# Reordering of the software-pipelined attention stage across the tensor, scalar and vector engines at the boundary between the two batches

A Trainium2 kernel in raw Bass, reviewed for correctness before it was run.

## The reference

~~~python
import numpy as np
import jax
import jax.numpy as jnp
def _softmax(x, axis=-1):
    return jax.nn.softmax(x, axis=axis)
def _gelu(x):
    return jax.nn.gelu(x, approximate=True)
def _silu(x):
    return jax.nn.silu(x)
def _sigmoid(x):
    return jax.nn.sigmoid(x)
def _layernorm(x, axis=-1, eps=1e-05):
    m = jnp.mean(x, axis=axis, keepdims=True)
    v = jnp.var(x, axis=axis, keepdims=True)
    return (x - m) / jnp.sqrt(v + eps)
def _scatter_add(tgt, idx, src, axis=0):
    return tgt.at[idx].add(src)
def _segment_sum(src, seg, n):
    return jax.ops.segment_sum(src, seg, n)
kernel_name = 'mk_xattn_ffn_d1_seqx_r8_42361f'
def setup_inputs(seed: int=0):
    np.random.seed(seed)
    _w = jnp.asarray
    def _rec_inputs():
        import jax
        import jax.numpy as jnp
        _rk = jax.random.key(seed)
        x = 7.22e-05 + 1 * jax.random.normal(jax.random.fold_in(_rk, 1), (2, 512, 128), jnp.float32)
        _lenS = 512 - jax.random.randint(jax.random.fold_in(_rk, 7), (2,), 0, max(1, 512 // 4) + 1, jnp.int32)
        _lenS2 = 32 - jax.random.randint(jax.random.fold_in(_rk, 8), (2,), 0, max(1, 32 // 4) + 1, jnp.int32)
        _ctx_1024P = jax.random.normal(jax.random.fold_in(_rk, 11), (2, 16, 128), jnp.float32)
        _ctx_1024c = jax.random.dirichlet(jax.random.fold_in(_rk, 511), 0.3 * jnp.ones((16,), jnp.float32), (2, 32))
        _ctx_1024t = jnp.einsum('bsk,bkd->bsd', _ctx_1024c, _ctx_1024P)
        _ctx_1024t = _ctx_1024t * jax.lax.rsqrt(jnp.mean(jnp.square(_ctx_1024t)) + 1e-12) * 0.953939
        ctx_1024 = 4.13588e-05 + 0.999923 * (_ctx_1024t + 0.3 * jax.random.normal(jax.random.fold_in(_rk, 611), (2, 32, 128), jnp.float32))
        _validS = jnp.arange(512)[None, :] < _lenS[:, None]
        _validS2 = jnp.arange(32)[None, :] < _lenS2[:, None]
        _causal = jnp.tril(jnp.ones((512, 512), dtype=bool))
        mask_BxS2_ik0 = jnp.where(jnp.broadcast_to(_validS2[:, :], (2, 32)), 0, 1).astype(jnp.int32)
        return (x, ctx_1024, mask_BxS2_ik0)
    x, ctx_1024, mask_BxS2_ik0 = _rec_inputs()
    def _L0_xattn_setup():
        import jax, jax.numpy as jnp
        import numpy as np
        EMB_DIM = 128
        NUM_HEADS = 16
        HEAD_DIM = EMB_DIM // NUM_HEADS
        B, S_Q, S_KV = (4, 256, 256)
        key = jax.random.key(seed)
        ks = jax.random.split(key, 12)
        s = EMB_DIM ** (-0.5)
        inp = {'q': jax.random.normal(ks[0], (B, S_Q, EMB_DIM), jnp.float32), 'k': jax.random.normal(ks[1], (B, S_KV, EMB_DIM), jnp.float32), 'v': jax.random.normal(ks[2], (B, S_KV, EMB_DIM), jnp.float32), 'mask': jax.random.randint(ks[3], (B, S_KV), 0, 2, jnp.int32), 'Wq': jax.random.normal(ks[4], (EMB_DIM, EMB_DIM), jnp.float32) * s, 'bq': jnp.zeros((EMB_DIM,), jnp.float32), 'Wk': jax.random.normal(ks[5], (EMB_DIM, EMB_DIM), jnp.float32) * s, 'bk': jnp.zeros((EMB_DIM,), jnp.float32), 'Wv': jax.random.normal(ks[6], (EMB_DIM, EMB_DIM), jnp.float32) * s, 'bv': jnp.zeros((EMB_DIM,), jnp.float32), 'Wo': jax.random.normal(ks[7], (EMB_DIM, EMB_DIM), jnp.float32) * s, 'bo': jnp.zeros((EMB_DIM,), jnp.float32)}
        return inp
    _L0_xattn_all = _L0_xattn_setup()
    _L0_xattn_in = {k: v for k, v in _L0_xattn_all.items() if k in ('Wq', 'bq', 'Wk', 'bk', 'Wv', 'bv', 'Wo', 'bo')}
    del _L0_xattn_all
    def _L0_ffn_setup():
        import jax, jax.numpy as jnp
        import numpy as np
        D_MODEL = 128
        D_FF = 512
        N_EXPERTS = 8
        TOP_K = 2
        def _ffn(x, w1, b1, w2, b2):
            h = jax.nn.gelu(x @ w1.T + b1)
            return h @ w2.T + b2
        key = jax.random.key(seed)
        ks = jax.random.split(key, 12)
        s = 0.02
        x = jax.random.normal(ks[0], (4, 256, D_MODEL), dtype=jnp.float32)
        shared_w1 = jax.random.normal(ks[1], (D_FF, D_MODEL), dtype=jnp.float32) * s
        shared_b1 = jnp.zeros((D_FF,), dtype=jnp.float32)
        shared_w2 = jax.random.normal(ks[2], (D_MODEL, D_FF), dtype=jnp.float32) * s
        shared_b2 = jnp.zeros((D_MODEL,), dtype=jnp.float32)
        router_w = jax.random.normal(ks[3], (N_EXPERTS, D_MODEL), dtype=jnp.float32) * s
        router_b = jnp.zeros((N_EXPERTS,), dtype=jnp.float32)
        spec_w1 = jax.random.normal(ks[4], (N_EXPERTS, D_FF, D_MODEL), dtype=jnp.float32) * s
        spec_b1 = jnp.zeros((N_EXPERTS, D_FF), dtype=jnp.float32)
        spec_w2 = jax.random.normal(ks[5], (N_EXPERTS, D_MODEL, D_FF), dtype=jnp.float32) * s
        spec_b2 = jnp.zeros((N_EXPERTS, D_MODEL), dtype=jnp.float32)
        return dict(x=x, shared_w1=shared_w1, shared_b1=shared_b1, shared_w2=shared_w2, shared_b2=shared_b2, router_w=router_w, router_b=router_b, spec_w1=spec_w1, spec_b1=spec_b1, spec_w2=spec_w2, spec_b2=spec_b2)
    _L0_ffn_all = _L0_ffn_setup()
    _L0_ffn_in = {k: v for k, v in _L0_ffn_all.items() if k in ('shared_w1', 'shared_b1', 'shared_w2', 'shared_b2', 'router_w', 'router_b', 'spec_w1', 'spec_b1', 'spec_w2', 'spec_b2')}
    del _L0_ffn_all
    return {'x': x, 'ctx_1024': ctx_1024, 'mask_BxS2_ik0': mask_BxS2_ik0, 'L0_xattn_Wq': _L0_xattn_in['Wq'], 'L0_xattn_bq': _L0_xattn_in['bq'], 'L0_xattn_Wk': _L0_xattn_in['Wk'], 'L0_xattn_bk': _L0_xattn_in['bk'], 'L0_xattn_Wv': _L0_xattn_in['Wv'], 'L0_xattn_bv': _L0_xattn_in['bv'], 'L0_xattn_Wo': _L0_xattn_in['Wo'], 'L0_xattn_bo': _L0_xattn_in['bo'], 'L0_ffn_shared_w1': _L0_ffn_in['shared_w1'], 'L0_ffn_shared_b1': _L0_ffn_in['shared_b1'], 'L0_ffn_shared_w2': _L0_ffn_in['shared_w2'], 'L0_ffn_shared_b2': _L0_ffn_in['shared_b2'], 'L0_ffn_router_w': _L0_ffn_in['router_w'], 'L0_ffn_router_b': _L0_ffn_in['router_b'], 'L0_ffn_spec_w1': _L0_ffn_in['spec_w1'], 'L0_ffn_spec_b1': _L0_ffn_in['spec_b1'], 'L0_ffn_spec_w2': _L0_ffn_in['spec_w2'], 'L0_ffn_spec_b2': _L0_ffn_in['spec_b2']}
def reference(x, ctx_1024, mask_BxS2_ik0, L0_xattn_Wq, L0_xattn_bq, L0_xattn_Wk, L0_xattn_bk, L0_xattn_Wv, L0_xattn_bv, L0_xattn_Wo, L0_xattn_bo, L0_ffn_shared_w1, L0_ffn_shared_b1, L0_ffn_shared_w2, L0_ffn_shared_b2, L0_ffn_router_w, L0_ffn_router_b, L0_ffn_spec_w1, L0_ffn_spec_b1, L0_ffn_spec_w2, L0_ffn_spec_b2):
    import jax
    import jax.numpy as jnp
    def _L0_xattn_ref(q, k, v, mask, Wq, bq, Wk, bk, Wv, bv, Wo, bo):
        import jax, jax.numpy as jnp
        import numpy as np
        EMB_DIM = 128
        NUM_HEADS = 16
        HEAD_DIM = EMB_DIM // NUM_HEADS
        B, S_Q, S_KV = (4, 256, 256)
        Bsz, Sq, E = q.shape
        Skv = k.shape[1]
        H, D = (NUM_HEADS, HEAD_DIM)
        scale = D ** (-0.5)
        qh = (q @ Wq.T + bq).reshape(Bsz, Sq, H, D).transpose(0, 2, 1, 3)
        kh = (k @ Wk.T + bk).reshape(Bsz, Skv, H, D).transpose(0, 2, 1, 3)
        vh = (v @ Wv.T + bv).reshape(Bsz, Skv, H, D).transpose(0, 2, 1, 3)
        attn = jnp.einsum('bhqd,bhkd->bhqk', qh, kh) * scale
        valid = mask != 0
        all_invalid = ~jnp.any(valid, axis=-1, keepdims=True)
        safe = valid | all_invalid
        attn = jnp.where(safe[:, None, None, :], attn, -jnp.inf)
        attn = jax.nn.softmax(attn, axis=-1)
        attn = jnp.where(all_invalid.reshape(Bsz, 1, 1, 1), 0.0, attn)
        out = jnp.einsum('bhqk,bhkd->bhqd', attn, vh)
        out = out.transpose(0, 2, 1, 3).reshape(Bsz, Sq, E)
        return out @ Wo.T + bo
    def _L0_ffn_ref(x, shared_w1, shared_b1, shared_w2, shared_b2, router_w, router_b, spec_w1, spec_b1, spec_w2, spec_b2):
        import jax, jax.numpy as jnp
        import numpy as np
        D_MODEL = 128
        D_FF = 512
        N_EXPERTS = 8
        TOP_K = 2
        def _ffn(x, w1, b1, w2, b2):
            h = jax.nn.gelu(x @ w1.T + b1)
            return h @ w2.T + b2
        B, T, D = x.shape
        xf = x.reshape(-1, D)
        U = xf.shape[0]
        logits = xf @ router_w.T + router_b
        routing = jax.nn.softmax(logits, axis=-1)
        sel_w, sel_idx = jax.lax.top_k(routing, TOP_K)
        sel_w = sel_w / sel_w.sum(axis=-1, keepdims=True)
        comb = jnp.zeros_like(routing).at[jnp.arange(U)[:, None], sel_idx].set(sel_w)
        shared_out = _ffn(xf, shared_w1, shared_b1, shared_w2, shared_b2)
        def body(acc, params):
            w1, b1, w2, b2, we = params
            return (acc + we[:, None] * _ffn(xf, w1, b1, w2, b2), None)
        acc0 = jnp.zeros_like(shared_out)
        acc, _ = jax.lax.scan(body, acc0, (spec_w1, spec_b1, spec_w2, spec_b2, comb.T))
        return (shared_out + acc).reshape(B, T, D)
    x = x + _L0_xattn_ref(_layernorm(x, axis=-1), ctx_1024, ctx_1024, mask_BxS2_ik0, L0_xattn_Wq, L0_xattn_bq, L0_xattn_Wk, L0_xattn_bk, L0_xattn_Wv, L0_xattn_bv, L0_xattn_Wo, L0_xattn_bo)
    x = x + _L0_ffn_ref(_layernorm(x, axis=-1), L0_ffn_shared_w1, L0_ffn_shared_b1, L0_ffn_shared_w2, L0_ffn_shared_b2, L0_ffn_router_w, L0_ffn_router_b, L0_ffn_spec_w1, L0_ffn_spec_b1, L0_ffn_spec_w2, L0_ffn_spec_b2)
    return x
_drawn_inputs = setup_inputs
def setup_inputs(seed=0):
    import zlib
    import numpy as np
    out = dict(_drawn_inputs(seed))
    spreads = {'L0_xattn_bq': (0.0, 0.358),
     'L0_xattn_bk': (0.0, 0.8),
     'L0_xattn_bv': (0.0, 0.1),
     'L0_xattn_bo': (0.0, 0.1),
     'L0_ffn_shared_b1': (0.0, 0.416),
     'L0_ffn_shared_b2': (0.0, 0.1),
     'L0_ffn_router_b': (0.0, 0.1),
     'L0_ffn_spec_b1': (0.0, 0.541),
     'L0_ffn_spec_b2': (0.0, 0.1)}
    factors = {}
    for name, (base, spread) in spreads.items():
        noise = np.random.default_rng([zlib.crc32(name.encode()), seed]).standard_normal(out[name].shape)
        drawn = base * np.exp(spread * noise) if base else spread * noise
        out[name] = jnp.asarray(drawn.astype(out[name].dtype))
    for name, factor in factors.items():
        out[name] = (out[name] * factor).astype(out[name].dtype)
    return out
~~~

## The kernel before

This version passed the check below.

Parts that the change does not touch are left out, as marked.

~~~python
from contextlib import ExitStack
import concourse.bass as bass
from concourse import mybir
ALU = mybir.AluOpType
ACT = mybir.ActivationFunctionType
F32 = mybir.dt.float32
F32R = mybir.dt.float32r
I32 = mybir.dt.int32
U32 = mybir.dt.uint32
AX_X = mybir.AxisListType.X
P = 128
HEADS, HD = 16, 8
NEG = -1e30
EPS = 1e-5
C_WK, C_WV, C_WQ, C_WO = 0, P, 2 * P, 3 * P
C_CTX = 4 * P
HALF = 3
PLAIN = 1
def xattn_moe_kernel(nc, x, params, rows, mask, experts, out):
    B, S, D = x.shape
    KEYS = mask.shape[1] // B
    HK = HEADS * KEYS
    T = S // P
    NT = B * T
    NE = experts.shape[0]
    R = NE - 1
    F = experts.shape[2] // 2
    FC = F // P
    HC = HK // P
    HG = P // KEYS
    VC = HG * (HD + 1)
    SCALE = float(HD) ** -0.5
    C_CTX4 = C_CTX + B * KEYS
    C_BQ = C_CTX4 + B * P
    C_BK = C_BQ + 1
    C_WR = C_BQ + 2
    C_B1 = C_WR + R
    C_B2 = C_B1 + NE * FC
    R_BO, R_BR, R_BV = 0, P, P + R
    LAST = NE - 1
    assert params.shape[1] == C_B2 + NE and S == 512 and D == P and HK == 512
    assert B == 2 and HALF % 2 == 1 and (LAST - HALF - 1) % 2 == 0
    combt_dram = nc.dram_tensor("combt_scratch", [R, B, S], F32, kind="Internal").ap()
    def slot(e):
        return e % 2 if e else 2
    with ExitStack() as ctx:
        def sb(name, shape, dt=F32):
            return ctx.enter_context(nc.sbuf_tensor(name, shape, dt))
        def sem(name):
            return ctx.enter_context(nc.semaphore(name))
# ... lines 51 to 60 left out
        xb = sb("xb", [P, B, T, P])
        x2 = sb("x2", [P, B, T, P])
        xn = sb("xn", [P, B, T, P])
        stats = sb("stats", [P, T, 6])
# ... lines 65 to 116 left out
        ps = [ctx.enter_context(nc.psum_tensor(f"ps{i}", [P, 1024], F32)) for i in range(4)]
        def bank(i):
            return ps[i // 2][:, 512 * (i % 2):512 * (i % 2) + 512]
        QP = ((0, (0, 1), 5, 1), (0, (2, 3), 0, 2), (1, (0, 1, 2, 3), 0, 1))
        SB = (3, 4)
        TB = 5
        NP = ((0, (0, 1), 0), (0, (2, 3), 1), (1, (0, 1, 2, 3), 4))
        NORMED = (2, 3)
        MB = (6, 7, 2)
        O_, OT_, Y_ = slice(0, HC * VC), slice(256, 384), slice(384, 512)
        DB = (2, 3, 2, 6, 7, 5)
        BB = ((2, 3), (6, 7))
# ... lines 129 to 138 left out
        groupany_ready, vb_ready, vaug_ready = sem("groupany_ready"), sem("vb_ready"), sem("vaug_ready")
        wr_hi_ready, wr_ready = sem("wr_hi_ready"), sem("wr_ready")
        st_done = [sem(f"ln{k}_stats") for k in range(2)]
        mv_done = [sem(f"ln{k}_meanvar") for k in range(2)]
        ve_done = [sem(f"ln{k}_vareps") for k in range(2)]
        rs_done = [sem(f"ln{k}_rstd") for k in range(2)]
        xn_done = [sem(f"ln{k}_normed") for k in range(2)]
        tr_done = [sem(f"ln{k}_transposed") for k in range(2)]
        xt0_done, q_psum, qhi_done, qlo_done = sem("xt0_done"), sem("q_psum"), sem("qhi_done"), sem("qlo_done")
        xhi_done, xlo_done = sem("xhi_done"), sem("xlo_done")
        scores_done, max_done, shift_done, exp_done = (
            sem("scores_done"), sem("max_done"), sem("shift_done"), sem("exp_done"))
        ptr_done, probt_done, o_done, recip_done, on_done, ot_done, ont_done, y_done, x2_done = (
            sem("ptr_done"), sem("probt_done"), sem("o_done"), sem("recip_done"), sem("on_done"),
            sem("ot_done"), sem("ont_done"), sem("y_done"), sem("x2_done"))
        logit_psum, loghi_ready, logit_ready, top_ready, idx_ready, idxf_ready = (
            sem("logit_psum"), sem("loghi_ready"), sem("logit_ready"), sem("top_ready"), sem("idx_ready"),
            sem("idxf_ready"))
        gap_ready, tanh_ready, w12_ready = sem("gap_ready"), sem("tanh_ready"), sem("w12_ready")
        hot_ready, hotw_ready, comb_ready = sem("hot_ready"), sem("hotw_ready"), sem("comb_ready")
        combt_psum, combt_ready = sem("combt_psum"), sem("combt_ready")
        combt_stored = [sem(f"combt_stored{b}") for b in range(B)]
        half_comb_in = {(e, b): sem(f"half_comb_in{e}_{b}") for e in range(1, HALF) for b in range(B)}
        comb_in = [sem(f"comb_in{s}") for s in range(2)]
        w_in = [sem(f"w_in{s}") for s in range(3)]
        whi_done = [sem(f"w{n + 1}hi_done") for n in range(2)]
        wlo_done = [sem(f"w{n + 1}lo_done") for n in range(2)]
        b1_ready = sem("b1_ready")
        up_done, gelu_done, hhi_done, hlo_done, down_done = (
            sem("up_done"), sem("gelu_done"), sem("hhi_done"), sem("hlo_done"), sem("down_done"))
        acc_init, scaled_done, acc_done = sem("acc_init"), sem("scaled_done"), sem("acc_done")
        last_down, lastt_done, acct_done, base_done = (
            sem("last_down"), sem("lastt_done"), sem("acct_done"), sem("base_done"))
        back_done, fin_done, out_stored = sem("back_done"), sem("fin_done"), sem("out_stored")
        def columns(n, parts=QP):
            return slice(parts[n][1][0] * P, (parts[n][1][-1] + 1) * P)
        HALVE = (slice(0, S // 2), slice(S // 2, S))
        def unit(e):
            return e + HALF
        def hidden_bank(u, f):
            if (u, f) == (0, 2):
                return bank(SB[0])
            return bank(f if u == 2 * HALF - 1 else f % 2)
        def scaled_after(e, b):
            return 2 * (HALF - 1) + 2 * (e - HALF) + b + 1
        HALVES = [(e, b) for b in range(B) for e in range(HALF)]
        SCALED = {(e, b): b * (HALF - 1) + e for e, b in HALVES}
        block = ctx.enter_context(nc.Block())
        @block.sync
        def _(sp):
            sp.dma_start(xin[:, 0], x[0].rearrange("(p t) d -> p t d", t=T)).then_inc(x_in[0], 16)
            sp.dma_start(xin[:, 1], x[1].rearrange("(p t) d -> p t d", t=T)).then_inc(x_in[1], 16)
            def load_weights(e, s):
                sp.dma_start(wst[:, s], experts[e]).then_inc(w_in[s], 16)
            def load_comb(e, s):
                sp.dma_start(combb[:, s], combt_dram[e - 1].partition_broadcast(P)).then_inc(comb_in[s], 16)
            for e in range(HALF):
                load_weights(e, slot(e))
            sp.dma_start(par[:, C_B1:C_B2 + NE], params[:, C_B1:C_B2 + NE]).then_inc(biases_in, 16)
            for b in range(B):
                if b == 1:
                    for e in (HALF, HALF + 1):
                        sp.wait_ge(wlo_done[1], e - 1)
                        if PLAIN > e - 2:
                            sp.wait_ge(down_done, FC * (e - 1))
                        load_weights(e, e % 2)
                sp.wait_ge(combt_ready, b + 1)
                sp.dma_start(combt_dram[:, b], combt[:, b]).then_inc(combt_stored[b], 16)
                sp.wait_ge(combt_stored[b], 16)
                for e in range(1, HALF):
                    sp.dma_start(combb[:, e % 2, b],
                                 combt_dram[e - 1, b:b + 1].partition_broadcast(P)).then_inc(half_comb_in[e, b], 16)
            sp.wait_ge(scaled_done, SCALED[HALF - 2, 1])
            load_comb(HALF, 1)
            with sp.Fori(0, (LAST - HALF - 1) // 2) as i:
                e = i * 2 + HALF
                for j in range(2):
                    sp.wait_ge(wlo_done[1], e + j + 1)
                    load_weights(e + j + 2, 1 - j)
                    sp.wait_ge(scaled_done, scaled_after(e + j - 1, 1))
                    load_comb(e + j + 1, j)
            for b in range(B):
                sp.wait_ge(fin_done, T * (b + 1))
                sp.dma_start(out[b].rearrange("(p t) d -> p t d", t=T), fin[:, b]).then_inc(out_stored, 16)
            sp.wait_ge(out_stored, 16 * B)
        @block.gpsimd
        def _(pool):
# ... lines 226 to 291 left out
            for e, b in HALVES:
# ... lines 293 to 296 left out
                if e:
                    accumulate(b, SCALED[e, b], SCALED[e, b] - 1 if e > 1 else None)
                if (e, b) == (HALF - 2, B - 1):
                    split_w_lo(HALF, 1, 1)
# ... lines 301 to 312 left out
        def _(act):
# ... lines 314 to 316 left out
            def copy_xt0(n):
                b, tiles, norm_bank, _ = QP[n]
                act.wait_ge(tr_done[0], n + 1)
                act.activation(xt0[:, b, columns(n)], bank(norm_bank)[:, columns(n)], ACT.Copy).then_inc(xt0_done, 1)
            def q_high(n):
                b, tiles, _, q_bank = QP[n]
                act.wait_ge(q_psum, n + 1)
                act.activation(q_hi[:, b, columns(n)], bank(q_bank)[:, columns(n)], ACT.Identity,
# ... lines 325 to 332 left out
            def copy_probt(i):
# ... lines 334 to 336 left out
                act.activation(probt[:, i % 2], bank(TB), ACT.Copy).then_inc(probt_done, 1)
            def copy_ont(i):
                act.wait_ge(ot_done, i + 1)
                if i >= 2:
                    act.wait_ge(y_done, i - 1)
                act.activation(ont[:, i % 2], bank(MB[i % 3])[:, OT_], ACT.Copy).then_inc(ont_done, 1)
            def xt_high(n):
                b, tiles, norm_bank = NP[n]
                act.wait_ge(tr_done[1], n + 1)
                act.activation(xt_hi[:, b, columns(n, NP)], bank(norm_bank)[:, columns(n, NP)],
                               ACT.Copy).then_inc(xhi_done, 1)
            def router_tanh(b):
                act.wait_ge(gap_ready, b + 1)
                act.activation(tanhgap[:, b], gap[:, b], ACT.Tanh, scale=0.5).then_inc(tanh_ready, 1)
            def copy_combt(b):
                act.wait_ge(combt_psum, b + 1)
                act.activation(combt[:, b], bank(TB)[0:R], ACT.Copy).then_inc(combt_ready, 1)
            def gelu_half(u, f):
                e, b = HALVES[u]
                src = hidden_bank(u, f)
                b1 = par[:, C_B1 + e * FC + f:C_B1 + e * FC + f + 1]
                dst = slice(b * S, (b + 1) * S)
                act.wait_ge(up_done, FC * u + f + 1)
                if 0 < u <= PLAIN:
                    act.wait_ge(down_done, FC * (u - 1) + f + 1)
                if u > PLAIN:
                    act.wait_ge(hlo_done, FC * (u - 1 - PLAIN) + f + 1)
                act.activation(h_full[:, f, dst], src, ACT.Gelu_apprx_tanh, bias=b1).then_inc(gelu_done, 1)
                if u >= PLAIN:
                    if u > PLAIN:
                        act.wait_ge(down_done, FC * (u - 1) + f + 1)
                    act.activation(h_hi[:, f, dst], src, ACT.Gelu_apprx_tanh, bias=b1).then_inc(hhi_done, 1)
            def take_b1(e, s):
                act.activation(b1cur[:, s], par[:, bass.ds(C_B1 + e * FC, FC)], ACT.Copy).then_inc(b1_ready, 1)
            def gelu(e, s, f):
                src = ps[f % 2][:]
                b1 = b1cur[:, s, f:f + 1]
                act.wait_ge(b1_ready, e - HALF + 1)
                act.wait_ge(up_done, FC * unit(e) + f + 1)
                act.wait_ge(hlo_done, FC * (unit(e) - 1 - PLAIN) + f + 1)
                act.activation(h_full[:, f], src, ACT.Gelu_apprx_tanh, bias=b1).then_inc(gelu_done, 1)
                act.wait_ge(down_done, FC * (unit(e) - 1) + f + 1)
                act.activation(h_hi[:, f], src, ACT.Gelu_apprx_tanh, bias=b1).then_inc(hhi_done, 1)
            copy_xt0(0)
            copy_xt0(1)
            q_high(0)
            q_high(1)
            def attention_step(s):
                if 3 <= s < NT + 3:
                    copy_ont(s - 3)
                if 1 <= s <= NT:
                    copy_probt(s - 1)
                if s == 2:
                    q_high(2)
                if s < NT:
                    exp(s)
                if s == 1:
                    copy_xt0(2)
            for s in range(T + 4):
                attention_step(s)
                if s < HALF:
                    split_first_hi(s, 0)
                elif s < 2 * HALF:
                    split_first_hi(s - HALF, 1)
            xt_high(0)
            xt_high(1)
            copy_ont(T + 1)
            copy_probt(NT - 1)
            act.wait_ge(neghalf_ready, 1)
            act.activation(gelu_warm[:], neghalf[:], ACT.Gelu_apprx_tanh)
            act.wait_ge(biases_in, 16)
            for u in range(2 * HALF):
                for f in range(FC):
                    if (u, f) == (0, 1):
                        attention_step(T + 5)
                    gelu_half(u, f)
                    if (u, f) == (0, 2):
                        attention_step(T + 6)
                    if (u, f) == (0, 3):
                        router_tanh(0)
                    if (u, f) == (1, 0):
                        copy_combt(0)
                    if (u, f) == (1, 2):
                        xt_high(2)
                    if (u, f) == (2, 2):
                        router_tanh(1)
                    if (u, f) == (3, 2):
                        copy_combt(1)
            take_b1(HALF, 1)
            for f in range(FC):
                gelu(HALF, 1, f)
            take_b1(HALF + 1, 0)
            with act.Fori(0, (LAST - HALF - 1) // 2) as i:
                e = i * 2 + HALF
                for j in range(2):
                    for f in range(FC):
                        gelu(e + j + 1, j, f)
                    take_b1(e + j + 2, 1 - j)
            for f in range(FC):
                gelu(LAST, 0, f)
            for b in range(B):
                act.wait_ge(last_down, b + 1)
                for h in range(2):
                    act.activation(lastt[:, b, HALVE[h]], bank(4 + b)[:, HALVE[h]], ACT.Identity,
                                   bias=par[:, C_B2 + LAST:C_B2 + LAST + 1]).then_inc(lastt_done, 1)
        @block.vector
        def _(dve):
            dve.memset(ones_r[:].bitcast(F32), 1.0).then_inc(ones_ready, 1)
            def tile_stats(k, b, t, src):
                dve.bn_stats(stats[:, t], src[:, b, t]).then_inc(st_done[k], 1)
            def tile_meanvar(k, b, t):
                dve.wait_ge(st_done[k], T * b + t + 1)
                dve.bn_aggr(mv[:, k, b, t], stats[:, t]).then_inc(mv_done[k], 1)
            def var_eps(k, b):
                dve.wait_ge(mv_done[k], T * (b + 1))
                dve.tensor_scalar(vareps[:, k, b], mv[:, k, b, :, 1], EPS, None, ALU.add).then_inc(ve_done[k], 1)
# ... lines 453 to 457 left out
            def heads(ap):
                return ap.rearrange("p (h k) -> p h k", h=HEADS)
            def q_low(n):
                b, tiles, _, q_bank = QP[n]
                dve.wait_ge(qhi_done, n + 1)
                dve.scalar_tensor_tensor(out=q_lo[:, b, columns(n)], in0=bank(q_bank)[:, columns(n)],
                                         scalar=par[:, C_BQ:C_BQ + 1], in1=q_hi[:, b, columns(n)].bitcast(F32),
                                         op0=ALU.add, op1=ALU.subtract).then_inc(qlo_done, 1)
            def shift(i):
# ... lines 467 to 472 left out
                dve.tensor_tensor(heads(probs[:, i % T]), sc,
                                  rowmax[:, i % 2].unsqueeze(2).broadcast_to([P, HEADS, KEYS]),
                                  ALU.subtract).then_inc(shift_done, 1)
            def normalise(i):
                o = bank(MB[i % 3])[:, O_].rearrange("p (h c) -> p h c", h=HEADS)
                dve.wait_ge(o_done, i + 1)
# ... lines 479 to 482 left out
                dve.tensor_tensor(on[:, i % 2].rearrange("p (h d) -> p h d", h=HEADS), o[:, :, 0:HD],
                                  rrow[:, i % 2].unsqueeze(2).broadcast_to([P, HEADS, HD]),
                                  ALU.mult).then_inc(on_done, 1)
            def residual(i):
                dve.wait_ge(y_done, i + 1)
                dve.wait_ge(xb_ready, i // T + 1)
                dve.tensor_tensor(x2[:, i // T, i % T], bank(MB[i % 3])[:, Y_], xb[:, i // T, i % T],
                                  ALU.add).then_inc(x2_done, 1)
            def xt_low(n):
                b, tiles, norm_bank = NP[n]
                dve.wait_ge(xhi_done, n + 1)
                dve.tensor_tensor(xt_lo[:, b, columns(n, NP)], bank(norm_bank)[:, columns(n, NP)],
                                  xt_hi[:, b, columns(n, NP)].bitcast(F32), ALU.subtract).then_inc(xlo_done, 1)
            def split_w_hi(e, s, n):
                part = slice(n * F, (n + 1) * F)
                dve.wait_ge(w_in[s], e * 8 + (8 if s == 1 else 0))
                dve.wait_ge((up_done, down_done)[n], FC * (e + 2))
                dve.tensor_copy(w_hi[s][:, part], wst[:, s, part]).then_inc(whi_done[n], 1)
# ... lines 501 to 534 left out
            for t in range(T):
                tile_stats(0, 0, t, xin)
            for t in range(T):
                tile_meanvar(0, 0, t)
            var_eps(0, 0)
            dve.wait_ge(k_psum, 1)
            dve.tensor_scalar(k_full[:], bank(MB[1])[:, 0:B * KEYS], par[:, C_BK:C_BK + 1], SCALE,
                              ALU.add, ALU.mult).then_inc(k_ready, 1)
            dve.wait_ge(k_ready, 1)
            dve.tensor_copy(k_hi[:].bitcast(F32R), k_full[:]).then_inc(khi_ready, 1)
            dve.wait_ge(khi_ready, 1)
            dve.tensor_tensor(k_lo[:], k_full[:], k_hi[:], ALU.subtract).then_inc(klo_ready, 1)
            norm(0, 0, xin)
            dve.wait_ge(x_in[1], 16)
            for t in range(T):
                tile_stats(0, 1, t, xin)
            for t in range(T):
                tile_meanvar(0, 1, t)
            var_eps(0, 1)
            dve.wait_ge(mask_in, 16)
            dve.tensor_scalar(isvalid[:], maskb[:], 0.0, None, ALU.not_equal).then_inc(valid_ready, 1)
            dve.wait_ge(valid_ready, 1)
            dve.tensor_reduce(anyvalid[:], isvalid[:].rearrange("p (b k) -> p b k", b=B), AX_X,
                              ALU.max).then_inc(any_ready, 1)
            q_low(0)
            q_low(1)
            dve.wait_ge(v_psum, 1)
            dve.wait_ge(rows_in, 16)
            dve.tensor_tensor(vb[:], bank(MB[0])[:, 0:B * P].rearrange("p (b d) -> p b d", b=B),
                              rowb[:, R_BV:R_BV + P].unsqueeze(1).broadcast_to([P, B, P]), ALU.add).then_inc(vb_ready, 1)
            dve.wait_ge(groupmask_ready, 3)
            dve.wait_ge(any_ready, 1)
            dve.tensor_tensor(groupany[:], groupmask[:].unsqueeze(1).broadcast_to([P, B, HG]),
                              anyvalid[:].unsqueeze(2).broadcast_to([P, B, HG]), ALU.mult).then_inc(groupany_ready, 1)
            dve.tensor_copy(vaug[:, :, :, :, HD].rearrange("p b c g -> p (b c) g"),
                            groupmask[:].unsqueeze(1).broadcast_to([P, B * HC, HG])).then_inc(vaug_ready, 1)
            dve.wait_ge(vb_ready, 1)
            dve.wait_ge(groupany_ready, 1)
            for b in range(B):
                dve.tensor_tensor(vaug[:, b, :, :, 0:HD],
                                  vb[:, b].rearrange("p (c h d) -> p c h d", c=HC, h=HG),
                                  groupany[:, b].unsqueeze(1).unsqueeze(3).broadcast_to([P, HC, HG, HD]),
                                  ALU.mult).then_inc(vaug_ready, 1)
            def attention_step(s):
                if s >= 4:
                    b, t = divmod(s - 4, T)
                    dve.wait_ge(x2_done, s - 3)
                    tile_stats(1, b, t, x2)
                    if t == T - 1:
                        tile_meanvar(1, b, t)
                        var_eps(1, b)
                if s < NT:
                    shift(s)
                if s == 2:
                    q_low(2)
                if s >= 4 and t < T - 1:
                    tile_meanvar(1, b, t)
                if s == T + 3:
                    norm(1, 0, x2)
                if 2 <= s < NT + 2:
                    normalise(s - 2)
                if 3 <= s < NT + 3:
                    residual(s - 3)
            for s in range(T + 5):
                attention_step(s)
                if s == 0:
                    norm(0, 1, xin)
                if s == T + 3:
                    xt_low(0)
                    xt_low(1)
                if s == 1:
                    dve.tensor_copy(wr2[:, 0:R], par[:, C_WR:C_WR + R]).then_inc(wr_hi_ready, 1)
                    dve.wait_ge(wr_hi_ready, 1)
                    dve.tensor_tensor(wr2[:, R:2 * R], par[:, C_WR:C_WR + R], wr2[:, 0:R].bitcast(F32),
                                      ALU.subtract).then_inc(wr_ready, 1)
            attention_step(T + 5)
            route_top(0)
            attention_step(T + 6)
            attention_step(T + 7)
            route_weights(0)
            norm(1, 1, x2)
            dve.wait_ge(biases_in, 16)
            def start_sum(b, u):
                dve.wait_ge(down_done, FC * (u + 1))
                dve.tensor_scalar(acc[:, b], bank(DB[u]), par[:, C_B2:C_B2 + 1], None,
                                  ALU.add).then_inc(acc_init, 1)
            def weigh_half(u):
                e, b = HALVES[u]
                dve.wait_ge(down_done, FC * (u + 1))
                dve.wait_ge(half_comb_in[e, b], 16)
                if e > 1:
                    dve.wait_ge(acc_done, SCALED[e, b] - 1)
                dve.scalar_tensor_tensor(out=scaled[:, b], in0=bank(DB[u]), scalar=par[:, C_B2 + e:C_B2 + e + 1],
                                         in1=combb[:, e % 2, b], op0=ALU.add, op1=ALU.mult).then_inc(scaled_done, 1)
            def h_low_half(u, f):
                dst = slice(HALVES[u][1] * S, (HALVES[u][1] + 1) * S)
                dve.wait_ge(gelu_done, FC * u + f + 1)
                dve.wait_ge(hhi_done, FC * (u - PLAIN) + f + 1)
                dve.tensor_tensor(h_lo[:, f, dst], h_full[:, f, dst], h_hi[:, f, dst].bitcast(F32),
                                  ALU.subtract).then_inc(hlo_done, 1)
            for u in range(PLAIN, 2 * HALF):
                for f in range(FC):
                    if f == FC - 1 and u > 0:
                        if HALVES[u - 1][0]:
                            weigh_half(u - 1)
                        else:
                            start_sum(HALVES[u - 1][1], u - 1)
                    h_low_half(u, f)
# ... lines 643 to 655 left out
            def weigh(e, s):
                b2 = par[:, bass.ds(C_B2 + e, 1)]
                dve.wait_ge(down_done, FC * (unit(e) + 1))
                dve.wait_ge(comb_in[s], e * 8 - (8 if s == 1 else 16))
                for b in range(B):
                    dve.wait_ge(acc_done, scaled_after(e - 1, b))
# ... lines 662 to 684 left out
            for b in range(B):
                dve.wait_ge(acct_done, b + 1)
                dve.tensor_tensor(base[:, b].rearrange("p t d -> p (t d)"), bank(b),
                                  x2[:, b].rearrange("p t d -> p (t d)"), ALU.add).then_inc(base_done, 1)
            for b in range(B):
                dve.wait_ge(base_done, b + 1)
# ... lines 691 to 696 left out
        def _(pe):
# ... lines 698 to 700 left out
            def transpose_first(n):
                b, tiles, norm_bank, _ = QP[n]
                if n == 2:
                    pe.wait_ge(xt0_done, 2)
                for t in tiles:
                    pe.wait_ge(xn_done[0], T * b + t + 1)
                    mm = pe.transpose(bank(norm_bank)[:, t * P:(t + 1) * P], xn[:, b, t], ident[:])
                mm.then_inc(tr_done[0], 1)
            def project_q(n):
                b, tiles, _, q_bank = QP[n]
                pe.wait_ge(xt0_done, n + 1)
                if n == 2:
# ... lines 713 to 715 left out
            def transpose_second(n):
                b, tiles, norm_bank = NP[n]
                for t in tiles:
                    pe.wait_ge(xn_done[1], T * b + t + 1)
                    mm = pe.transpose(bank(norm_bank)[:, t * P:(t + 1) * P], xn[:, b, t], ident[:])
                mm.then_inc(tr_done[1], 1)
            def scores(i):
                b, t = divmod(i, T)
                for n, (part_b, tiles, _, _) in enumerate(QP):
                    if (b, t) == (part_b, tiles[0]):
                        pe.wait_ge(qlo_done, n + 1)
                if t == 0:
# ... lines 728 to 745 left out
            def attend(i):
# ... lines 747 to 751 left out
                if i > 2:
                    pe.wait_ge(x2_done, i - 2)
                for c in range(HC):
                    mm = pe.matmul(bank(MB[i % 3])[:, c * VC:(c + 1) * VC], probt[:, i % 2, c * P:(c + 1) * P],
                                   vaug[:, i // T, c].rearrange("p h c -> p (h c)"), start=True, stop=True)
                mm.then_inc(o_done, 1)
            def transpose_on(i):
                pe.wait_ge(on_done, i + 1)
                pe.transpose(bank(MB[i % 3])[:, OT_], on[:, i % 2], ident[:]).then_inc(ot_done, 1)
            def project_out(i):
                pe.wait_ge(ont_done, i + 1)
                pe.matmul(bank(MB[i % 3])[:, Y_], ont[:, i % 2], par[:, C_WO:C_WO + P],
                          start=True, stop=True).then_inc(y_done, 1)
            def router(b):
                pe.wait_ge(xlo_done, NORMED[b])
                pe.wait_ge(probt_done, NT)
                for t in range(T):
                    o = bank(TB)[:, t * 2 * R:(t + 1) * 2 * R]
# ... lines 770 to 777 left out
            def up_half(u, f):
# ... lines 779 to 783 left out
                if (u, f) == (0, 2):
                    pe.wait_ge(shift_done, NT - 1)
                elif n > 0 and n <= FC * PLAIN:
                    pe.wait_ge(gelu_done, n)
                elif n > 0:
                    pe.wait_ge(hhi_done, n - FC * PLAIN)
                if u == 2 * HALF - 1 and f == 2:
                    pe.wait_ge(scaled_done, SCALED[HALVES[2]])
                wh, wl = (w[slot(e)][:, f * P:(f + 1) * P] for w in (w_hi, w_lo))
# ... lines 793 to 796 left out
            def down_half(u, f):
                e, b = HALVES[u]
                o = bank(DB[u])
                if f == 0:
                    if u == 0:
                        pe.wait_ge(x2_done, NT - 2)
                    if u == 1:
                        pe.wait_ge(shift_done, NT)
                    if u == 2:
                        pe.wait_ge(acc_init, 1)
                    if u == 3:
                        pe.wait_ge(x2_done, NT - 1)
                    if u == 4:
                        pe.wait_ge(x2_done, NT)
                    if u == 5:
                        pe.wait_ge(combt_ready, B)
# ... lines 813 to 815 left out
                if u < PLAIN:
                    pe.wait_ge(gelu_done, FC * u + f + 1)
                    pe.matmul(o, wst[:, slot(e), w2], h_full[:, f, dst], start=first,
                              stop=last).then_inc(down_done, 1)
                else:
                    pe.wait_ge(wlo_done[1], e + 1)
                    pe.wait_ge(hlo_done, FC * (u - PLAIN) + f + 1)
# ... lines 823 to 828 left out
                    pe.wait_ge(wlo_done[0], e + 1)
                pe.wait_ge(hhi_done, FC * (unit(e) - PLAIN) + (f - 1))
                wh, wl = (w[s][:, f * P:(f + 1) * P] for w in (w_hi, w_lo))
                for b in range(B):
                    o = ps[f % 2][:, b * S:(b + 1) * S]
                    pe.matmul(o, wl, xt_hi[:, b], start=True, stop=False)
                    pe.matmul(o, wh, xt_lo[:, b], start=False, stop=False)
                    mm = pe.matmul(o, wh, xt_hi[:, b], start=False, stop=True)
                mm.then_inc(up_done, 1)
            def down(e, s, f):
                if f == 0:
                    pe.wait_ge(scaled_done, scaled_after(e - 2, 1))
                    pe.wait_ge(wlo_done[1], e + 1)
                pe.wait_ge(hlo_done, FC * (unit(e) - PLAIN) + f + 1)
                wh, wl = (w[s][:, F + f * P:F + (f + 1) * P] for w in (w_hi, w_lo))
                for b in range(B):
                    o = ps[2 + s][:, b * S:(b + 1) * S]
                    hh, hl = (h[:, f, b * S:(b + 1) * S] for h in (h_hi, h_lo))
                    pe.matmul(o, wl, hh, start=(f == 0), stop=False)
                    pe.matmul(o, wh, hl, start=False, stop=False)
                    mm = pe.matmul(o, wh, hh, start=False, stop=(f == FC - 1))
                mm.then_inc(down_done, 1)
            pe.wait_ge(ident_ready, 2)
            keep_clock(13, SB[0])
            pe.wait_ge(params_in, 16)
            pe.matmul(bank(MB[1])[:, 0:B * KEYS], par[:, C_WK:C_WK + P],
                      par[:, C_CTX:C_CTX + B * KEYS], start=True, stop=True).then_inc(k_psum, 1)
            for b in range(B):
                mm = pe.matmul(bank(MB[0])[:, b * P:(b + 1) * P], par[:, C_CTX4 + b * P:C_CTX4 + (b + 1) * P],
                               par[:, C_WV:C_WV + P], start=True, stop=True)
            mm.then_inc(v_psum, 1)
            keep_clock(2, SB[0])
            transpose_first(0)
            transpose_first(1)
            keep_clock(2, SB[0])
            project_q(0)
            project_q(1)
            keep_clock(3, SB[0])
            pe.wait_ge(ones_ready, 1)
            scores(0)
            def attention_step(s):
                if s + 1 < NT:
                    scores(s + 1)
                if 3 <= s < NT + 3:
                    project_out(s - 3)
                if 1 <= s <= NT:
                    attend(s - 1)
                if s == T + 3:
                    keep_clock(5, QP[0][3])
                    transpose_second(0)
                    transpose_second(1)
                if 2 <= s < NT + 2:
                    transpose_on(s - 2)
                if s == 0:
                    keep_clock(10, TB)
                if s < NT:
                    transpose_probs(s)
            for s in range(T + 4):
                attention_step(s)
                if s == 0:
                    transpose_first(2)
                if s == 1:
                    project_q(2)
            project_out(T + 1)
            up_half(0, 0)
            attend(NT - 1)
            transpose_on(T + 2)
            up_half(0, 1)
            up_half(0, 2)
            attention_step(T + 5)
            up_half(0, 3)
            pe.wait_ge(wr_ready, 1)
            router(0)
            attention_step(T + 6)
            for u in range(1, 2 * HALF):
                for f in range(FC):
                    if (u, f) == (1, 3):
                        pe.wait_ge(shift_done, NT)
                        transpose_second(2)
                    if (u, f) == (2, 1):
                        pe.wait_ge(combt_ready, 1)
                        router(1)
                    if (u, f) == (3, 3):
                        transpose_comb(1)
                    if u == 1:
                        down_half(u - 1, f)
                    if (u, f) == (1, 2):
                        transpose_comb(0)
                    up_half(u, f)
                    if u > 1:
                        down_half(u - 1, f)
            for f in range(FC):
                up(HALF, 1, f)
                down_half(2 * HALF - 1, f)
            pe.wait_ge(scaled_done, SCALED[HALF - 2, 1])
# ... lines 924 to 932 left out
            def down_last(f, b):
# ... lines 934 to 937 left out
                pe.matmul(bank(4 + b), w_hi[0][:, w2], hl, start=False, stop=False)
                return pe.matmul(bank(4 + b), w_hi[0][:, w2], hh, start=False, stop=(f == FC - 1))
            def transpose_acc(b):
                pe.wait_ge(hhi_done, FC * (unit(LAST) + 1 - PLAIN))
# ... lines 942 to 967 left out
_OUT = (2, 512, 128)
def kernel(**inputs):
# ... lines 970 to 985 left out
    arrays = {
        "x": x,
        "params": np.concatenate([
            a[n + "Wk"].T, a[n + "Wv"].T, a[n + "Wq"].T, a[n + "Wo"].T, ctx.reshape(batches * keys, width).T,
            np.tile(ctx, (1, width // keys, 1)).reshape(batches * width, width).T,
# ... lines 991 to 998 left out
    for name, value in arrays.items():
        value = np.ascontiguousarray(value)
        feeds[f"in_{name}"] = value
        args.append(nc.dram_tensor(f"in_{name}", value.shape, mybir.dt.from_np(value.dtype),
                                   kind="ExternalInput").ap())
    args.append(nc.dram_tensor("out", _OUT, F32, kind="ExternalOutput").ap())
    xattn_moe_kernel(nc, *args)
    r = run_bass_kernel_spmd(nc, [feeds], core_ids=[0])
    return r.results[0]["out"]
~~~

## The change

The change finishes batch 0's attention one pipeline step earlier, so that its second layernorm, transpose and high/low split start sooner. Tile `T - 1` is handled in the same step as tile `T - 2` through the helpers `after` and `TILES`. The second layernorm of batch 0 moves to step `T + 2`. The transposes and the scalar engine's `xt_high` copies are issued inside step `T + 3`, ahead of later attention work, so the expert FFN can begin earlier.

~~~diff
--- before.py
+++ after.py
@@ -178,8 +178,14 @@
         def hidden_bank(u, f):
             if (u, f) == (0, 2):
                 return bank(SB[0])
             return bank(f if u == 2 * HALF - 1 else f % 2)
+        TILES = ((0,), (1,), (2, 3), (), (4,), (5,), (6,), (7,))
+        def after(s, stage):
+            i = s - stage
+            if i == T - 1 or not 0 <= i < NT:
+                return ()
+            return (i, i + 1) if i == T - 2 else (i,)
         def scaled_after(e, b):
             return 2 * (HALF - 1) + 2 * (e - HALF) + b + 1
         HALVES = [(e, b) for b in range(B) for e in range(HALF)]
         SCALED = {(e, b): b * (HALF - 1) + e for e, b in HALVES}
@@ -381,14 +387,19 @@
             copy_xt0(1)
             q_high(0)
             q_high(1)
             def attention_step(s):
-                if 3 <= s < NT + 3:
-                    copy_ont(s - 3)
+                for i in after(s, 3)[:1]:
+                    copy_ont(i)
                 if 1 <= s <= NT:
                     copy_probt(s - 1)
+                for i in after(s, 3)[1:]:
+                    copy_ont(i)
                 if s == 2:
                     q_high(2)
+                if s == T + 3:
+                    xt_high(0)
+                    xt_high(1)
                 if s < NT:
                     exp(s)
                 if s == 1:
                     copy_xt0(2)
@@ -397,10 +408,8 @@
                 if s < HALF:
                     split_first_hi(s, 0)
                 elif s < 2 * HALF:
                     split_first_hi(s - HALF, 1)
-            xt_high(0)
-            xt_high(1)
             copy_ont(T + 1)
             copy_probt(NT - 1)
             act.wait_ge(neghalf_ready, 1)
             act.activation(gelu_warm[:], neghalf[:], ACT.Gelu_apprx_tanh)
@@ -575,27 +584,29 @@
                                   vb[:, b].rearrange("p (c h d) -> p c h d", c=HC, h=HG),
                                   groupany[:, b].unsqueeze(1).unsqueeze(3).broadcast_to([P, HC, HG, HD]),
                                   ALU.mult).then_inc(vaug_ready, 1)
             def attention_step(s):
-                if s >= 4:
-                    b, t = divmod(s - 4, T)
-                    dve.wait_ge(x2_done, s - 3)
-                    tile_stats(1, b, t, x2)
-                    if t == T - 1:
-                        tile_meanvar(1, b, t)
-                        var_eps(1, b)
+                tiles = TILES[s - 4] if s >= 4 else ()
+                for i in tiles:
+                    dve.wait_ge(x2_done, i + 1)
+                    tile_stats(1, i // T, i % T, x2)
+                if T - 1 in tiles or NT - 1 in tiles:
+                    for i in tiles:
+                        tile_meanvar(1, i // T, i % T)
+                    var_eps(1, tiles[-1] // T)
                 if s < NT:
                     shift(s)
                 if s == 2:
                     q_low(2)
-                if s >= 4 and t < T - 1:
-                    tile_meanvar(1, b, t)
-                if s == T + 3:
+                if tiles and tiles[-1] not in (T - 1, NT - 1):
+                    for i in tiles:
+                        tile_meanvar(1, i // T, i % T)
+                if s == T + 2:
                     norm(1, 0, x2)
-                if 2 <= s < NT + 2:
-                    normalise(s - 2)
-                if 3 <= s < NT + 3:
-                    residual(s - 3)
+                for i in after(s, 2):
+                    normalise(i)
+                for i in after(s, 3):
+                    residual(i)
             for s in range(T + 5):
                 attention_step(s)
                 if s == 0:
                     norm(0, 1, xin)
@@ -868,17 +879,22 @@
             scores(0)
             def attention_step(s):
                 if s + 1 < NT:
                     scores(s + 1)
-                if 3 <= s < NT + 3:
-                    project_out(s - 3)
+                if s == T + 1:
+                    transpose_on(T - 1)
+                for i in after(s, 3)[:1]:
+                    project_out(i)
+                if s == T + 3:
+                    transpose_second(0)
+                    transpose_second(1)
                 if 1 <= s <= NT:
                     attend(s - 1)
                 if s == T + 3:
                     keep_clock(5, QP[0][3])
-                    transpose_second(0)
-                    transpose_second(1)
-                if 2 <= s < NT + 2:
+                for i in after(s, 3)[1:]:
+                    project_out(i)
+                if 2 <= s < NT + 2 and s != T + 1:
                     transpose_on(s - 2)
                 if s == 0:
                     keep_clock(10, TB)
                 if s < NT:
~~~

## The check

The check is the build for the chip, then a run in the instruction-level simulator with its race detector on. The run must end, and the outputs must be finite and agree with the reference within bounds. The ways it can end:

A. it passes
B. a data race: two accesses to the same memory (SBUF, PSUM or DRAM) that nothing orders, a PSUM bank conflict among them
C. a semaphore race: a wait that different increments can meet, or an increment or clear that is not ordered with a wait and can change what the wait sees
D. deadlock or hang: instructions wait on each other for ever, whether the build finds the cycle, the simulator stops, or the run times out
E. NaN or inf turns up in an output or on the way
F. wrong values: finite, but they differ from the reference by more than the check allows
G. a read of memory that was never written or still holds another tile's data, or an access out of bounds
H. the build refuses the kernel: no space, an operand or instruction that the hardware rules do not allow, or a check of the builder such as low-precision accumulation
I. the chip stops the program with an error

## The review, before the run

With T=4 and NT=8, `after(s, 3)` gives 0, 1, (2,3), (), 4, 5, 6, 7 for s=3..10. `after(s, 2)` gives the same sequence for s=2..9. `TILES[s - 4]` covers tiles 0..7 once each for s=4..11. The hand-expanded step 8 on PE and ACT (`project_out(T + 1)`, `attend(NT - 1)`, `transpose_on(T + 2)`, `copy_ont(T + 1)`, `copy_probt(NT - 1)`) still matches.

**Counts and order.** PE runs `transpose_on` as 0,1 (s=2,3), 2 (s=4), 3 (s=5), 4, 5, 6, 7. It runs `project_out` as 0, 1, 2, 3, 4, and so on. ACT runs `copy_ont` in the same order. Each of `ot_done`, `ont_done`, `y_done`, `on_done` and `x2_done` is still incremented in tile order by one engine. No count is skipped.

**Deadlock, steps 4 to 7.**
- `normalise(3)` in DVE step 4 needs `attend(3)`. That needs `x2_done` ≥ 1 from `residual(0)` in step 3, and `copy_probt(3)` in ACT step 4. Both are available.
- `transpose_on(3)` in PE step 5 needs `on_done` ≥ 4, from DVE step 4.
- `project_out(3)` comes after `attend(4)` and needs `copy_ont(3)`, which ACT issues after `copy_probt(4)`. `attend(4)` needs `x2_done` ≥ 2, from DVE step 4.
- `residual(2)` and `residual(3)` close in DVE step 5.
- `norm(1, 0, x2)` in step 6 follows `var_eps(1, 0)`. If the hidden part computes the reciprocal deviation on Pool, any Pool wait on ACT's first weight split is met by the end of ACT step 5.
- ACT step 7 runs `xt_high` before `exp(7)`. It needs `tr_done[1]`, which PE gives before it asks for `exp_done` of tile 7. No cycle was found.

**Reused buffers.** `ont[1]` is rewritten by `copy_ont(3)` after `y_done` ≥ 2. The visible ring over `MB` still holds through `pe.wait_ge(x2_done, i - 2)`, and each tile's steps within its bank remain a serial chain. `xn[:, 0]` is rewritten long after the first transposes were consumed through `qhi_done`. `stats` keeps its t-indexed slots in DVE order, with `st_done` waits before each aggregation. `down_half` still waits for the residual that last used each bank of `MB`.

**PSUM banks 0 and 1 in PE step 7 deserve the least trust.** `NP[1]` is `(0, (2, 3), 1)`, so `transpose_second(1)` writes bank 1, columns 256:512. `keep_clock(5, QP[0][3])` also uses bank 1, because `QP[0]` is `(0, (0, 1), 5, 1)`.

Before the change the dummy matmuls preceded the transposes on the same engine, so they were over before `tr_done[1]` let anyone read. Now the order is `transpose_second(0)`, `transpose_second(1)`, `attend(6)`, `keep_clock(5, bank 1)`.

Bank 1's readers are `xt_high(1)` on ACT, after `tr_done[1]` ≥ 2, and `xt_low(1)` on DVE, after `xhi_done` ≥ 2. Nothing makes PE wait for either before the dummy matmuls. PE's intervening waits are in `attend(6)`: `x2_done` ≥ 4, which is met earlier, and presumably `probt_done` ≥ 7, and ACT gives the latter in `copy_probt(6)`, just before it starts `xt_high(0)` and `xt_high(1)`. So PE finishes four narrow matmuls and begins writing bank 1 at about the time ACT reads it. The `xlo_done` protection can only arrive at `up_half(0, 0)`, which is later.

The body of `keep_clock` is hidden. With a 128-wide `ident` it most likely writes columns 0:128, so the values might survive. The Trainium skill's PSUM page states that a TensorE write and another engine's read of one bank and quadrant collide even at disjoint columns. The kernel itself guards by bank elsewhere: `attend` waits for `x2_done` although O and Y occupy different columns. If the dummy output is wider, it also overwrites the transposed activations. Either way this is an unordered write against reads.

**Shapes and numerics.** Formulas, dtypes and slices are unchanged. `tiles` is an empty tuple at step 7 and every use is guarded.

Chances: A 13%, B 73%, C 1%, D 5%, E 1%, F 5%, G 1%, H 0.5%, I 0.5%.

Forecast: B

## The result

The version failed with a data race.

~~~text
PsumBankConflict: PSUM bank conflict (core 0): Activation READ(ps0) and the earlier PE WRITE(ps0) both use PSUM bank 1, partitions 0-31, and nothing orders them: the earlier instruction is PE instruction #151 and engine Activation is only synchronized with PE instructions through #142. Two engines may not access one 2048-byte PSUM bank within the same 32-partition quadrant at the same time, reads included and whether or not their bytes overlap (here partitions 0-127 on PE and 0-127 on Activation): the bank is one single-ported RAM per partition and the hardware does not arbitrate. On trn2 the NEFF runs to completion and NRT reports TRAINIUM_NC_ERROR_TYPE_PSUM_COLLISION (NRT_EXEC_COMPLETED_WITH_ERR, code 1004), a colliding read can return corrupted data and a colliding Activation or DVE write is mostly dropped; measured for every pairing of a PE write, an Activation read or write and a DVE read or write in one block, clean across quadrants and across banks. Order the two with a semaphore wait, or put them on different banks. (neuron-cc's scheduler fences such pairs, in a pass concourse does not run; Tile serializes the accesses to each PSUM bank.)
Prior Instruction I-1437 :  PE Matmult out=[dt.float32@ps0_set+512:[[1024, 128], [1, 128]]] in=[dt.float32@ident_set:[[128, 128], [1, 128]], dt.float32@ident_set:[[128, 128], [1, 128]]] start_tensor_calc=True stop_tensor_calc=True is_transpose=True tile_size=(128, 128) tile_position=(0, 0) 
Current Instruction I-346 : ACT Activation wait:S[ln1_transposed]>=2 out=[dt.float32r@xt_hi_set+256:[[1024, 128], [1, 256]]] in=[dt.float32@ps0_set+768:[[1024, 128], [1, 256]], 0, 1, 0] func=ActivationFunctionType.Copy  update:S[xhi_done]++1
~~~

## The repair

A later version passed the same check. Against the failing version:

~~~diff
--- before.py
+++ after.py
@@ -884,19 +884,19 @@
                     transpose_on(T - 1)
                 for i in after(s, 3)[:1]:
                     project_out(i)
                 if s == T + 3:
                     transpose_second(0)
                     transpose_second(1)
                 if 1 <= s <= NT:
                     attend(s - 1)
                 if s == T + 3:
-                    keep_clock(5, QP[0][3])
+                    keep_clock(0, QP[0][3])
                 for i in after(s, 3)[1:]:
                     project_out(i)
                 if 2 <= s < NT + 2 and s != T + 1:
                     transpose_on(s - 2)
                 if s == 0:
                     keep_clock(10, TB)
                 if s < NT:
                     transpose_probs(s)
             for s in range(T + 4):
~~~

## Why

The fault is the order of two pieces of tensor-engine work at step `s == T + 3`, that is step 7, and both use PSUM bank 1.

`NP[1]` is `(0, (2, 3), 1)`. So `transpose_second(1)` puts the transposed tiles 2 and 3 of batch 0 into bank 1, columns 256 to 511. `QP[0]` is `(0, (0, 1), 5, 1)`, so `keep_clock(5, QP[0][3])` sends its dummy work to bank 1 too.

Before the change, `keep_clock` came first and the transposes followed. Whoever waited for `tr_done[1]` was thereby ordered behind the dummies. The change moved the transposes ahead of `attend(s - 1)` and left `keep_clock` behind. The tensor engine's step 7 now begins:

1. `project_out(4)`
2. `transpose_second(0)`, `transpose_second(1)`
3. `attend(6)`
4. `keep_clock(5, ...)` into bank 1

The scalar engine's step 7 runs `copy_ont(4)`, `copy_probt(6)`, `xt_high(0)` and `xt_high(1)`. `xt_high(1)` waits only for `act.wait_ge(tr_done[1], n + 1)`, which says nothing about later work on the tensor engine. Nothing printed makes `keep_clock` wait for `xhi_done` or `xlo_done`.

The message matches this piece by piece.

- **Reader:** it waits for `S[ln1_transposed]>=2`, reads 256 elements from `ps0_set+768` and writes `xt_hi_set+256`. Element 768 of `ps0` is column 256 of bank 1, so this is `xt_high(1)`.
- **Writer:** it is a transpose of `ident` by `ident` into 128 elements from `ps0_set+512`, which is columns 0 to 127 of bank 1. That is the dummy work.
- **Distance:** the scalar engine is synchronized through #142 and the writer is #151, nine later. `attend(6)` issues HC = 512 / 128 = 4 matmuls, and a `keep_clock` of 5 would add five more. That fits if #142 is the last transpose of `transpose_second(1)`. The bodies of `keep_clock` and part of `attend` are left out, so the count is consistent rather than proved.

The columns are disjoint, so the dummies do not overwrite the transposed data. The tool objects to one bank and quadrant being used by two engines with no order between them.

The repair changes one line: `keep_clock(5, QP[0][3])` becomes `keep_clock(0, QP[0][3])`. With a count of zero the call presumably issues nothing, so the tensor engine no longer writes bank 1 between the transposes and their readers. This removes the writer, and the check then found no other conflicting access, so it cures the fault and does not merely quiet the check. The price is whatever clock-keeping those five operations gave; no timing is shown.

`xt_low(1)` on the vector engine reads the same part of bank 1 after `xhi_done`. By the same reasoning it was unordered against the dummies, and the repair covers it as well. The tool reported only the first pair.

The whole change, the `transpose_second` move included, stands unaltered in the version that passed, with `TILES`, `after`, the merged tile `T - 1`, the earlier `norm(1, 0, x2)` and the earlier `xt_high` calls. Moving `xt_high` put the read ahead of `exp(7)` on the scalar engine. At its old place, right after the loop, no printed line orders it behind the dummies either (not run).

Two other repairs would follow from the same reading: issuing `keep_clock` before the transposes again, or giving it a bank that no other engine touches at that time and that holds nothing still needed (both not run). The evidence does not settle whether the accesses would overlap in actual time.

## On a chip

It can do harm on a chip if the two accesses overlap in time: the Trainium skill's page "PSUM — Partial Sum Buffer" reports that a TensorE write against a ScalarE read of one bank and quadrant raises `PSUM_COLLISION` even at disjoint columns, and that colliding reads mostly return wrong data. Here such a read could put wrong values into `xt_hi`, which feeds the expert matmuls. How often the overlap would occur is not shown.

## The review in hindsight

The review forecast B and named the pair that the tool reported: `keep_clock` on the tensor engine against `xt_high(1)` on the scalar engine, in bank 1.

The deciding step was to resolve both bank numbers from their tables, `NP[1]` and `QP[0][3]`, and then compare the order of the two calls before and after the change. From there it asked what makes the tensor engine wait for the readers, and found "Nothing makes PE wait for either before the dummy matmuls."

It also guessed that the hidden dummy "most likely writes columns 0:128". The message confirms this with 128 elements from `ps0_set+512`. It did not let the disjoint columns close the suspicion, because the conflict rule goes by bank and quadrant.

Its clearances of the step order, the counts and the reused buffers are consistent with the repaired version, which kept all of that and passed.

## What to carry to other kernels

When work is reordered within one engine, list every instruction that used to stand before a semaphore increment and now stands after it: that semaphore no longer orders its waiters behind it. Include dummy work such as clock-keeping matmuls, since they write a PSUM bank like any other. Resolve bank numbers that come from tables, and compare accesses by bank and quadrant, because disjoint columns do not make two engines safe.
